# A change to a kernel

A Trainium2 kernel in Tile. Each change is traced through the code before it is run; then its result is given, and at the end why.

## The inputs

From the reference program:

~~~python
kernel_name = 'mk_adj_preln_d4_adj_256_5be0ea'
~~~

The reference program's inputs, by name, type and shape:

~~~text
x: float32 [4096, 256]
adj: int32 [4096, 4096]
L0_gnn_W: float32 [256, 256]
L0_gnn_a: float32 [4, 128]
L1_gnn_W: float32 [256, 256]
L1_gnn_a: float32 [512, 1]
L2_gnn_weights: float32 [4, 256, 64]
L2_gnn_biases: float32 [4, 64]
L2_gnn_phis: float32 [4, 128, 1]
L3_gnn_Wq: float32 [256, 256]
L3_gnn_bq: float32 [256]
L3_gnn_Wk: float32 [256, 256]
L3_gnn_bk: float32 [256]
L3_gnn_Wv: float32 [256, 256]
L3_gnn_bv: float32 [256]
~~~

## The kernel

This version passes the check below. Parts that the changes do not touch are left out, as marked.

~~~python
from contextlib import ExitStack
import concourse.bass as bass
import concourse.tile as tile
from concourse import mybir
from concourse.bass import ts
from concourse.masks import make_identity
from concourse._compat import with_exitstack
F32 = mybir.dt.float32
F16 = mybir.dt.float16
BF16 = mybir.dt.bfloat16
I32 = mybir.dt.int32
AF = mybir.ActivationFunctionType
ALU = mybir.AluOpType
AX = mybir.AxisListType
PSUM = bass.MemoryType.PSUM
DRAM = bass.MemoryType.DRAM
P = 128
D = 256
KC = D // P
IB = 512
SUB = IB // P
JG = 4
EPS = 1e-5
NEG = -(2.0**100)
TO_L3 = 1e4 * 2.0**-100
LAG = 3
U32 = mybir.dt.uint32
F8 = mybir.dt.float8e4
CH = 256
TOPK = 24
CAPS = [
    23, 14, 13, 12, 12, 11, 11, 10, 10, 10, 9, 9, 9, 9, 9, 8,
    8, 8, 8, 7, 7, 7, 7, 6, 6, 6, 6, 5, 5, 5, 4, 3,
]
KEPT = 15
MORE = CAPS[0] - KEPT
MARK = 4096.0
PAIR = D * 8
FAR = -1e30
W = 264
WL = W + TOPK
ORDER = [0, 30] + [b for k in range(1, 15) for b in (k, 30 - k)] + [15, 31]
LATE = [
    (30, 31), (28, 29), (26, 27), (0,), (24, 25), (1,), (2,), (3, 4), (23,), (5, 6), (7, 8),
    (9,), (10, 11), (12, 13), (14,), (15, 16), (17, 18), (19, 20), (21, 22),
]
RING = 36 * 512
AT_ONCE = 8
EARLY = 6
OWN = 2 * D + 12
# ... lines 51 to 56 stand in the diff
        self.ctx, self.tc, self.nc = ctx, tc, tc.nc
        self.x_in, self.adj, self.out = x, adj, out
        self.n = x.shape[0]
        self.nt = self.n // P
    def run(self, w0, a0, w1, a1, w2, b2, phi2, wq, bq, wk, bk, wv, bv):
        tc, nc = self.tc, self.nc
        with ExitStack() as ctx:
            const = self.const = ctx.enter_context(tc.tile_pool(name="s_const", bufs=1))
            self.dram = ctx.enter_context(tc.tile_pool(name="s_dram", bufs=1, space=DRAM))
            self.work = ctx.enter_context(tc.tile_pool(name="s_work", bufs=1))
            nc.scalar.preload_act_table_set("natural_log_exp_and_others")
            E = mybir.EngineType
            with tc.manual_schedule(engines={E.PE, E.DVE, E.Activation, E.SP}):
                self.given = (w1, a1, w2, b2, phi2, wq, bq, wk, bk, wv, bv)
                self.lists(w0, a0)
            return self.layers()
    def constants(self):
        nc, const = self.nc, self.const
        self.ident = const.tile([P, P], F32, name="s_ident")
        make_identity(nc, self.ident)
        self.ident_bf = const.tile([P, P], BF16, name="s_ident_bf")
        nc.vector.tensor_copy(self.ident_bf, self.ident)
        self.mark = const.tile([P, P], BF16, name="s_mark")
        nc.vector.tensor_scalar(self.mark, self.ident, MARK, None, ALU.mult)
        self.below = const.tile([P, P], BF16, name="s_below")
        ones = self.ones = const.tile([P, P], BF16, name="s_ones")
        nc.vector.memset(ones, 1.0)
        nc.vector.memset(self.below, -1.0)
        nc.gpsimd.affine_select(
            out=self.below, in_=self.below, pattern=[[-1, P]], compare_op=ALU.is_ge, fill=0.0,
            base=0, channel_multiplier=1,
        )
        self.eps = const.tile([P, 1], F32, name="s_eps")
        nc.vector.memset(self.eps, EPS)
        self.over = self.const.tile([P, 1], F32, name="s_over_mark")
        nc.vector.memset(self.over, -MARK)
        self.none = self.const.tile([P, 1], F32, name="s_none_n")
        nc.vector.memset(self.none, float(n))
    def load_w(self, name, w):
        w_sb = self.const.tile([P, KC, D], F32, name=f"s_w_{name}")
        if len(w.shape) == 3:
            for c in range(KC):
                self.nc.sync.dma_start(
                    out=w_sb[:, c, :].rearrange("p (h f) -> p h f", h=4),
                    in_=w[:, ts(c, P), :].rearrange("h p f -> p h f"),
                )
        else:
            self.nc.sync.dma_start(out=w_sb, in_=w.rearrange("(c p) f -> p c f", p=P))
        return w_sb
    def extended(self, name, w, a, H, bias=None):
        nc, const = self.nc, self.const
        per = D // H
        we = const.tile([P, KC, W], F32, name=f"s_we_{name}")
        nc.gpsimd.memset(we[:, :, D:W], 0.0)
        if len(w.shape) == 3:
            for c in range(KC):
                nc.sync.dma_start(
                    out=we[:, c, 0:D].rearrange("p (h f) -> p h f", h=4),
                    in_=w[:, ts(c, P), :].rearrange("h p f -> p h f"),
                )
        else:
            nc.sync.dma_start(out=we[:, :, 0:D], in_=w.rearrange("(c p) f -> p c f", p=P))
        ab = self.work.tile([P, 2, H, per], F32, name=f"s_a_{name}", tag="ab", bufs=2)
        for k in range(2):
            nc.sync.dma_start(
                out=ab[:, k], in_=a[:, k * per : (k + 1) * per].partition_broadcast(P)
            )
        be = None
        rows = [(we[:, c, :]) for c in range(KC)]
        if bias is not None:
            be = const.tile([P, W], F32, name=f"s_be_{name}")
            nc.sync.dma_start(
                out=be[:, 0:D].rearrange("p (h f) -> p h f", h=4), in_=bias.partition_broadcast(P)
            )
            rows.append(be)
        yield
        for i, r in enumerate(rows):
            if i and H == 4:
                yield
            for k, at in ((1, D), (0, D + H)):
# ... lines 137 to 141 left out
        yield we, be
    def weights(self):
# ... lines 144 to 146 left out
        next(second)
        third = self.extended("l2", w2, phi2, 4, bias=b2)
        next(third)
# ... lines 150 to 159 left out
        yield
        self.we1, _ = next(second)
        *_, (self.we2, self.be2) = third
        nc.scalar.activation(self.wq, self.wq, AF.Copy, scale=0.125)
        nc.scalar.activation(self.bqkv[:, 0:D], self.bqkv[:, 0:D], AF.Copy, scale=0.125)
        yield
# ... lines 166 to 173 left out
        both = self.pool.tile([P, 2, EARLY, W], F32, name="s_none", tag="g", bufs=4)
        both = both.rearrange("p u k w -> p (u k w)")
# ... lines 176 to 185 left out
    def lists(self, w0, a0):
        tc, nc, nt, n = self.tc, self.nc, self.nt, self.n
        self.ok = self.const.tile([P, 8], F32, name="s_ok")
        nc.vector.memset(self.ok, 1.0)
        with ExitStack() as ctx:
# ... lines 191 to 196 left out
            self.sums = self.pool.tile([P, nt, 4], F32, name="s_sums", bufs=1)
# ... lines 198 to 200 left out
    def scan(self, w0, a0):
        nc, nt, n = self.nc, self.nt, self.n
# ... lines 203 to 206 left out
        def load(upto):
            while state["load"] < min(upto, 4 * nt):
# ... lines 209 to 212 left out
        def cast(upto):
            while state["cast"] < min(upto, 4 * nt):
# ... lines 215 to 218 left out
                nc.scalar.activation(
                    low[r][:, quarter(q)], raw.pop(q), AF.Copy, saturate=False,
                    accum_out=self.sums[:, r, h : h + 1],
# ... lines 222 to 239 left out
        def stats(g):
            norms[g] = self.norms_of(self.pool, xl(g), 4, f"t{g}")
            for k in range(4):
                next(norms[g])
        def roots(g):
            next(norms[g])
        def scaled(g):
            scale[g] = next(norms[g])
        bring(0)
        first = self.extended("l0", w0, a0, 4)
        next(first)
# ... lines 251 to 266 left out
        def run(engine, at):
            for work in todo[engine].pop(at, ()):
                work()
        def table(u):
# ... lines 271 to 282 left out
            yield
# ... lines 284 to 286 left out
            yield
# ... lines 288 to 299 left out
            yield
        made = {}
        def tick(k):
            if k < 2 * groups:
                made[k] = table(k)
            for u in (k, k - 1, k - 2):
                if u in made:
                    next(made[u])
# ... lines 308 to 314 left out
        for j in range(nt // 2):
            plan("act", 8 * j + 8, lambda j=j: self.number(j))
            stages = self.early(j)
            step = lambda stages=stages: next(stages)
# ... lines 319 to 326 left out
        plan("pe", steps + 1, lambda: next(sorting))
        plan("dve", steps + 2, lambda: next(sorting))
# ... lines 329 to 331 left out
        def mark(at):
# ... lines 333 to 338 left out
            if g == 3:
                self.merge(r, cand.pop(r))
# ... lines 341 to 350 left out
        for at in range(8, end + 1):
            if at == steps - 16:
                next(later)
# ... lines 354 to 369 left out
        next(later)
        self.checks()
    def constants(self):
        nc, const, pool = self.nc, self.const, self.pool
        nt, n = self.nt, self.n
# ... lines 375 to 413 left out
        Q = TOPK + 1
        self.num = pool.tile([P, Q], F32, name="s_num", bufs=1)
        nc.gpsimd.iota(
            self.num, pattern=[[-1, Q]], base=TOPK, channel_multiplier=0,
# ... lines 418 to 428 left out
        nc.gpsimd.affine_select(
            out=self.below, in_=self.below, pattern=[[-1, P]], compare_op=ALU.is_ge, fill=0.0,
# ... lines 431 to 461 left out
    def apart(self, j):
        nc = self.nc
        top = self.top.pop(j)
# ... lines 465 to 484 left out
        nc, nt, n = self.nc, self.nt, self.n
# ... lines 486 to 489 left out
    def early(self, j):
# ... lines 491 to 500 left out
        yield
# ... lines 502 to 516 left out
        yield
        nc.vector.tensor_reduce(tot, p.rearrange("p u k h -> p u h k"), AX.X, ALU.add)
        me = pool.tile([P, 2, D], F32, name=f"s_mee_{j}", tag="mee", bufs=2)
        nc.vector.tensor_tensor(
            me.rearrange("p u (h d) -> p u h d", h=H),
# ... lines 522 to 524 left out
        for u in range(2):
            yield
# ... lines 527 to 530 left out
        yield
        acc = self.pp.tile([P, IB], F32, name=f"s_ae_{j}", tag="ps")
        acc = acc.rearrange("p (u d) -> p u d", u=2)
        nc.tensor.matmul(acc, lhsT=self.ident, rhs=me, start=True, stop=False)
        yield
        for k in range(E):
# ... lines 537 to 539 left out
            yield
        nc.scalar.copy(two[:, :, D : 2 * D], acc)
        yield
    def norms_of(self, pool, x, m, name, minus=None):
        nc = self.nc
        mv = pool.tile([P, m, 2], F32, name=f"s_mv_{name}", tag=f"mv{m}", bufs=2)
        for k in range(m):
# ... lines 547 to 549 left out
            if m > 1:
                yield None
# ... lines 552 to 560 left out
        yield None
# ... lines 562 to 571 left out
        yield rn
    def sort(self):
        nc, nt = self.nc, self.nt
# ... lines 575 to 577 left out
        nc.vector.tensor_reduce(edges, self.sums, AX.X, ALU.add)
# ... lines 579 to 581 left out
        Q = TOPK + 1
# ... lines 583 to 585 left out
        hot = lst.tile([P, Q, nt], BF16, name="s_hot", bufs=1)
        nc.vector.tensor_tensor(
            hot, deg.unsqueeze(1).to_broadcast([P, Q, nt]),
            num.unsqueeze(2).to_broadcast([P, Q, nt]), ALU.is_equal,
        )
        hf = hot.rearrange("p q t -> p (q t)")
        parts = [(a, min(a + IB, Q * nt)) for a in range(0, Q * nt, IB)]
# ... lines 593 to 599 left out
        yield
        run = self.ran = wide("s_run")[:, : Q * nt].rearrange("p (q t) -> p q t", q=Q)
        rf = run.rearrange("p q t -> p (q t)")
        place = wide("s_where")[:, : Q * nt]
        for (a, b), bank in zip(parts, total):
# ... lines 605 to 608 left out
        for (a, b), bank in zip(parts, rank):
# ... lines 610 to 612 left out
        nc.vector.tensor_reduce(posf, place.rearrange("p (q t) -> p t q", q=Q), AX.X, ALU.add)
# ... lines 614 to 616 left out
        yield
# ... lines 618 to 633 left out
        nc, nt, ok, found, lst = self.nc, self.nt, self.ok, self.found, self.pool
# ... lines 635 to 650 left out
        nc, tc, nt, n = self.nc, self.tc, self.nt, self.n
# ... lines 652 to 672 left out
    def own_rows(self, i, after=None):
# ... lines 674 to 685 left out
        nc, nt, n, near = self.nc, self.nt, self.n, self.near
# ... lines 687 to 828 left out
    def normed(self, pool, xt, name):
# ... lines 830 to 844 left out
        yield None
        h = pool.tile([P, D], F32, name=f"s_h_{name}", tag="h", bufs=2)
        act(h, xt, AF.Relu, bias=at, scale=r)
        yield h
    def turned(self, pool, h, name):
# ... lines 850 to 856 left out
        yield None
# ... lines 858 to 861 left out
        yield ht
    def bank(self, name):
        if self.groups is None:
            return self.pp.tile([P, IB], F32, tag="ps", name=name)
        k = self.free.pop(0)
# ... lines 867 to 873 left out
    def writes(self, m):
# ... lines 875 to 879 left out
        for o in self.written:
            if o is not self.latest:
                self.tc.declare_no_dep(m.ins, o, reason="TensorE's own, and read in between")
# ... lines 883 to 897 left out
    def covered(self, g, start, size):
        for a, b, some in self.ever:
            if a < start + size and start < b:
                for o in some:
                    self.tc.declare_no_dep(g, o, reason="its block's last is waited for")
    def behind(self, got, product):
        for f in got:
            self.tc.declare_no_dep(product.ins, f, reason="VectorE's products come in between")
        return product
# ... lines 907 to 927 left out
    def layers(self):
        tc, nc, nt = self.tc, self.nc, self.nt
        with ExitStack() as ctx:
            big = self.big = ctx.enter_context(tc.tile_pool(name="s_big", bufs=1))
# ... lines 932 to 938 left out
            self.rows = [rx[:, b, D : D + W] for b in range(nt)]
# ... lines 940 to 942 left out
            self.ring = big.tile([P, RING], F32, name="s_ring")
# ... lines 944 to 970 left out
    def late(self):
        nc, pool, nt, H = self.nc, self.pool, self.nt, 4
        slots = RING // W
        ring = self.ring[:, : slots * W].rearrange("p (k w) -> p k w", w=W)
        todo, held, at, past, got = list(range(len(LATE))), {}, 0, self.past, {}
        exps, sums, behind, turning, rows = {}, {}, {}, {}, {}
# ... lines 977 to 994 left out
        def deliver():
            while pending:
                b = pending.pop(0)
# ... lines 998 to 1001 left out
                self.tc.declare_no_dep(s, group="rows", reason="places differ")
                self.tc.add_to_no_dep_group("rows", s)
                self.told.append(s)
        def fill(i):
            nonlocal at
            deliver()
            while todo and todo[0] <= i + 4:
                m, K = size(todo[0])
                s = (at if at + m * K <= slots else 0) if K else 0
                if any(s < e and b < s + m * K for b, e in held.values()):
                    return
                j = todo.pop(0)
                low, high = s * W, (s + m * K) * W
                ends = [e for a, b, e in past if a < high and low < b]
                past[:] = [(a, b, e) for a, b, e in past if not (a < high and low < b)]
                for u, b in enumerate(LATE[j]):
                    for k in range(K):
                        last[j] = g = take(
                            ring[:, s + u * K + k, :], self.tab[0],
                            self.near[:, b, EARLY + k : EARLY + k + 1],
                        )
                        got.setdefault(j, []).append(g)
                        if u == k == 0:
                            for _, end in ends:
                                self.tc.add_manual_dep(
                                    g, end.name,
                                    mybir.DependencyInfo(
                                        mybir.DependencyClass.Sync, mybir.DependencyReason.DATA
                                    ),
                                    reason="the group's slots are free",
                                )
                        self.covered(g, (s + u * K + k) * W, W)
                last.setdefault(j, last.get(j - 1))
                if j + 2 < len(LATE) and j > 2:
                    self.own_rows(j + 2, last[j - 1])
                held[j] = (s, s + m * K)
                at = s + m * K if K else at
        def gathered(i):
            m, K = size(i)
            return ring[:, held[i][0] : held[i][1], :].rearrange("p (n k) w -> p n k w", n=m)
        def scores(i):
            m, K = size(i)
            if K == 0:
                return
            e = pool.tile([P, 2 * 9 * H], F32, name=f"s_e_0_{i}", tag="e0", bufs=3)
            flat = e[:, : m * (K + 1) * H]
            e = flat.rearrange("p (n k h) -> p n k h", n=m, h=H)
            most, src = part(i, 2 * D, 2 * D + H), part(i, 2 * D + H, 2 * D + 2 * H)
            near = e[:, :, :K, :]
            nc.vector.tensor_tensor(
                near, gathered(i)[:, :, :, D : D + H],
                src.unsqueeze(2).to_broadcast([P, m, K, H]), ALU.add,
            )
            nc.vector.scalar_tensor_tensor(near, near, 0.2, near, ALU.mult, ALU.max)
            nc.scalar.copy(e[:, :, K, :], most)
            by_head = e.rearrange("p n k h -> p n h k")
            top = pool.tile([P, 2, H], F32, name=f"s_m_0_{i}", tag="m0", bufs=3)[:, :m, :]
            nc.vector.tensor_reduce(top, by_head, AX.X, ALU.max)
            nc.vector.tensor_tensor(
                by_head, by_head, top.unsqueeze(3).to_broadcast([P, m, H, K + 1]), ALU.subtract
            )
            p = self.shares[:, ts(self.turns % 2, TOPK * H)][:, : m * (K + 1) * H]
            self.turns += 1
            nc.scalar.activation(p, flat, AF.Exp)
            exps[i] = p.rearrange("p (n k h) -> p n k h", n=m, h=H)
        def weigh(i):
# ... lines 1068 to 1070 left out
            me = pool.tile([P, 2, D], F32, name=f"s_me_0_{i}", tag="me0", bufs=4)[:, :m, :]
# ... lines 1072 to 1074 left out
            else:
                p = exps.pop(i)
# ... lines 1077 to 1086 left out
            nc.vector.tensor_tensor(
                by_heads(me), by_heads(early),
                share.unsqueeze(3).to_broadcast([P, m, H, D // H]), ALU.mult,
            )
            if K == 0:
                sums[i] = me
                return
            acc = self.pacc.tile([P, 2, D], F32, tag="acc", name=f"s_acc_0_{i}")[:, :m, :]
            nc.tensor.matmul(acc, lhsT=self.ident, rhs=me, start=True, stop=False)
            g, some = gathered(i), []
            for u in range(m):
                for k0 in range(0, K, AT_ONCE):
# ... lines 1099 to 1105 left out
                    self.covered(scaled.ins, (held[i][0] + u * K + k0) * W, (k1 - k0) * W)
# ... lines 1107 to 1112 left out
            sums[i] = acc
            start, end = held[i]
            past.append((start * W, end * W, (some[:-1], some[-1])))
            self.ever.append((start * W, end * W, some[:-1]))
        def settle(i):
            m, _ = size(i)
            xt, acc = part(i, 0, D), sums.pop(i)
# ... lines 1120 to 1122 left out
            yield
            nc.vector.scalar_tensor_tensor(ex, ex, 0.0, xt, ALU.min, ALU.add)
            nc.vector.scalar_tensor_tensor(xt, acc, 0.0, ex, ALU.max, ALU.add)
            norm = self.norms_of(pool, xt if m > 1 else xt[:, 0, :], m, f"0_{i}", self.minus)
            for _ in range(m if m > 1 else 0):
                next(norm)
            next(norm)
            yield
            rn = next(norm)
# ... lines 1132 to 1141 left out
            yield
# ... lines 1143 to 1147 left out
            yield
# ... lines 1149 to 1154 left out
            yield
        steps = {}
        def go_on(i):
            if 0 <= i < len(LATE):
                if i not in steps:
                    steps[i] = settle(i)
                next(steps[i])
        for i in range(len(LATE) + 3):
            fill(i)
# ... lines 1164 to 1167 left out
            if i < len(LATE):
                scores(i)
# ... lines 1170 to 1173 left out
            if i < len(LATE):
                weigh(i)
                del held[i]
            go_on(i - 1)
        deliver()
    def layer(self, l):
        nc, nt, vs = self.nc, self.nt, {}
        wide = (W, WL, W, 2 * D)[l]
        slots = RING // wide
        ring = self.ring[:, : slots * wide].rearrange("p (k w) -> p k w", w=wide)
        todo, held, at = list(ORDER), {}, 0
# ... lines 1185 to 1187 left out
        def next_in_line(i):
            nonlocal last
# ... lines 1190 to 1193 left out
        def fill(i):
            nonlocal at
            while todo and nt - len(todo) <= i + AHEAD:
# ... lines 1197 to 1201 left out
                if any(s < e and b < s + room for b, e in held.values()) or (
                    l == 3 and len(held) > 3
                ):
                    return
                todo.pop(0)
                if l == 3:
                    vs[j] = self.pool.tile([P, D], F32, name=f"s_vself_{j}", tag="vself", bufs=5)
                    nc.sync.dma_start(out=vs[j], in_=self.tab[3][ts(j, P), D:])
                ends = [
                    e for a, b, e in past if a < (s + room) * wide and s * wide < b
                ]
                past[:] = [
                    (a, b, e) for a, b, e in past if not (a < (s + room) * wide and s * wide < b)
                ]
                for k in range(K):
                    at_k = self.near[:, j, k : k + 1]
                    g = self.fetch(ring[:, s + k, :], self.tab[l], at_k).ins
                    next_in_line(g)
                    self.got.setdefault((l, j), []).append(g)
                    if k == 0:
                        for _, last in ends:
                            self.tc.add_manual_dep(
                                g, last.name,
                                mybir.DependencyInfo(
                                    mybir.DependencyClass.Sync, mybir.DependencyReason.DATA
                                ),
                                reason="the block's slots are free",
                            )
                    self.covered(g, (s + k) * wide, wide)
                    for told in self.told:
                        self.tc.add_manual_dep(
                            g, told.name,
                            mybir.DependencyInfo(
                                mybir.DependencyClass.Sync, mybir.DependencyReason.DATA
                            ),
                            reason="every row",
                        )
                    self.told = []
                if more:
                    g = self.fetch(ring[:, s + KEPT, :], self.tab[l], self.far).ins
                    next_in_line(g)
                    self.got[l, j].append(g)
                    self.covered(g, (s + KEPT) * wide, wide)
                held[j] = (s, s + room)
                self.base[j] = s * wide
                at = s + room if K else at
        sums, behind, turning, flipped, rows = {}, {}, {}, {}, {}
        self.spot, signals, when = None, {}, {}
        def told_by(i, others, step):
            if step in signals:
                for o in others:
                    self.tc.declare_no_dep(i, o, reason="the step's last sum stands behind it")
                self.tc.add_manual_dep(
                    i, signals[step].name,
                    mybir.DependencyInfo(
                        mybir.DependencyClass.Sync, mybir.DependencyReason.DATA
                    ),
                    reason="the step's last sum stands behind what is read",
                )
        def settle(c):
            behind[c] = self.settle(l, c, sums.pop(c), made)
            for _ in range(2):
                next(behind[c])
        def room(k):
            if len(self.free) < k:
                upto("flip", done["norm"] - 1)
                upto("third", done["product"] - 1)
        def norm(d):
            if l < 3:
                room(1)
                turning[d] = self.turned(self.pool, next(behind.pop(d)), f"{l + 1}_{d}")
                next(turning[d])
                when["turn", d] = now, self.wrote
        def flip(d):
            if d in turning:
                flipped[d] = next(turning.pop(d))
                step, wrote = when["turn", d]
                if step < now:
                    told_by(self.read_by, wrote, step)
        def product(d):
            if l < 3:
                spot = self.spot is not None and self.owed.get(self.spot[1]) == 1
                room(1 if l == 1 or spot else 2)
                if d not in flipped:
                    upto("flip", done["product"])
                self.wrote = []
                rows[d] = self.advance(l + 1, d, flipped.pop(d), made)
                next(rows[d])
                when["row", d] = now, self.wrote
        def third(d):
# ... lines 1292 to 1298 stand in the diff
            while made and (len(made) > 1 or todo == []):
                i = self.send(*made.pop(0)).ins
# ... lines 1301 to 1353 stand in the diff
        G = self.slots(l, b)
        K = CAPS[b]
        more = b == 0
        e = pool.tile([P, TOPK, H], F32, name=f"s_e_{l}_{b}", tag="e", bufs=3)
        ek = e[:, : K + 1, :].rearrange("p k h -> p (k h)")
        if l < 3:
            src = mine[:, D + H : D + 2 * H]
            if l == 1:
                nc.scalar.activation(e[:, :G, 0], g[:, :G, D], AF.Identity, bias=src)
                nc.scalar.activation(e[:, K, :], mine[:, D : D + H], AF.Identity, bias=src)
            else:
                first = nc.vector.tensor_tensor(e[:, K, :], mine[:, D : D + H], src, ALU.add)
                nc.vector.tensor_tensor(
                    e[:, :G, :], g[:, :G, D : D + H],
                    src.unsqueeze(1).to_broadcast([P, G, H]), ALU.add,
                )
            if l == 1:
                self.mutual(b, g)
                nc.scalar.copy(self.near[:, b, 0:G], g[:, :G, WL - 1])
            if more:
                self.more_scores(l, mine, g[:, KEPT, :], e)
            slope = 0.01 if l == 1 else 0.2
            steep = nc.vector.scalar_tensor_tensor(ek, ek, slope, ek, ALU.mult, ALU.max)
            if l == 2:
                self.tc.declare_no_dep(steep.ins, first.ins, reason="another sum comes after it")
        else:
            q = self.shares[:, IB - D :]
            nc.scalar.copy(q, mine[:, 0:D])
            nc.scalar.copy(e[:, K, :], self.eself[:, b, :])
            for k0 in range(0, G, AT_ONCE):
                m = min(AT_ONCE, G - k0)
                kq = g[:, k0 : k0 + m, 0:D]
                scaled = nc.vector.tensor_tensor(
                    kq, kq, q.unsqueeze(1).to_broadcast([P, m, D]), ALU.mult
                )
                self.covered(scaled.ins, self.base[b] + k0 * self.wide, m * self.wide)
                nc.vector.tensor_reduce(
                    e[:, k0 : k0 + m, :], kq.rearrange("p k (h d) -> p k h d", h=4), AX.X, ALU.add
                )
            nc.vector.tensor_tensor(
                e[:, :G, :], e[:, :G, :],
                self.away[:, b, :G].unsqueeze(2).to_broadcast([P, G, 4]), ALU.add,
            )
            if more:
                self.more_scores(l, mine, g[:, KEPT, :], e)
        by_head = e[:, : K + 1, :].rearrange("p k h -> p h k")
        top = pool.tile([P, H], F32, name=f"s_m_{l}_{b}", tag="m", bufs=3)
        p = self.shares[:, ts(self.turns % 2, TOPK * H)].rearrange("p (k h) -> p k h", h=H)
        if l == 1:
            nc.vector.tensor_reduce(top, by_head, AX.X, ALU.max, negate=True)
            tot = pool.tile([P, H], F32, name=f"s_t_{l}_{b}", tag="t", bufs=3)
            nc.scalar.activation(ek, ek, AF.Exp, bias=top, accum_out=tot)
            return e, p, tot
        nc.vector.tensor_reduce(top, by_head, AX.X, ALU.max)
        nc.vector.tensor_tensor(
            by_head, by_head, top.unsqueeze(2).to_broadcast([P, H, K + 1]), ALU.subtract
        )
        nc.scalar.activation(p[:, : K + 1, :].rearrange("p k h -> p (k h)"), ek, AF.Exp)
        return p, p, None
    def mutual(self, b, g):
        nc, pool = self.nc, self.pool
        K = self.slots(1, b)
        eq = pool.tile([P, CAPS[0], TOPK - 1], BF16, name=f"s_eq_{b}", tag="eq", bufs=1)
        nc.vector.tensor_scalar(
            eq[:, :K, :], g[:, :K, W : WL - 1], self.own_f[:, b : b + 1], None, ALU.is_equal
        )
        self.seen.append(
            nc.vector.tensor_reduce(self.has[:, b, :K], eq[:, :K, :], AX.X, ALU.max).ins
        )
    def weigh(self, l, b, me, g, made):
        nc, pool = self.nc, self.pool
        H = 1 if l == 1 else 4
        G = self.slots(l, b)
        K = CAPS[b]
        more = b == 0
        exps, p, tot = made
        whole = lambda v: v[:, : K + 1, :].rearrange("p k h -> p h k")
        if tot is None:
            tot = pool.tile([P, H], F32, name=f"s_t_{l}_{b}", tag="t", bufs=3)
            nc.vector.tensor_reduce(tot, whole(p), AX.X, ALU.add)
# ... lines 1434 to 1444 left out
        mev = pool.tile([P, D], F32, name=f"s_me_{l}_{b}", tag="me", bufs=3)
        own = nc.vector.tensor_tensor(
            mev.rearrange("p (h d) -> p h d", h=H), me.rearrange("p (h d) -> p h d", h=H),
            p[:, K, :].unsqueeze(2).to_broadcast([P, H, D // H]), ALU.mult,
        )
        if more:
            rows = self.more_rows(l, p, g[:, KEPT, :])
            some.append(
                self.behind(self.got[l, b], nc.tensor.matmul(
                    acc[:, 0, :], lhsT=self.to_row, rhs=rows, start=False, stop=False
                )).ins
            )
        step = 2 if b in ORDER[-2:] else AT_ONCE
        for k0 in range(0, G, step):
            m = min(step, G - k0)
            v = g[:, k0 : k0 + m, v0 : v0 + D].rearrange("p k (h d) -> p k h d", h=H)
            scaled = nc.vector.tensor_tensor(
                v, v, p[:, k0 : k0 + m, :].unsqueeze(3).to_broadcast([P, m, H, D // H]), ALU.mult
            )
            self.covered(scaled.ins, self.base[b] + k0 * self.wide, m * self.wide)
            k = k0
            while k < k0 + m:
                n = min(2, k0 + m - k) if some else 1
                some.append(
                    self.behind(self.got.get((l, b), ()), nc.tensor.matmul(
                        acc[:, 0:n, :], lhsT=self.ident, rhs=g[:, k : k + n, v0 : v0 + D],
                        start=False, stop=False,
                    )).ins
                )
                k += n
        last = nc.tensor.matmul(
            acc[:, 0, :], lhsT=self.ident, rhs=mev, start=False, stop=True
        ).ins
        self.tc.declare_no_dep(last, own.ins, reason="the slots' products come after it")
        self.read = (some, last)
        return acc
    def settle(self, l, b, acc, made):
        nc, pool = self.nc, self.pool
        xt = self.x[b]
        yield None
        if l == 3:
            tag = ("out", "kv")[ORDER.index(b) % 2]
            wide_as = 2 * D if tag == "kv" else D
            y = pool.tile([P, wide_as], F32, name=f"s_out_{b}", tag=tag, bufs=3)[:, 0:D]
            nc.vector.tensor_reduce(y, acc.rearrange("p u d -> p d u"), AX.X, ALU.add)
            made.append((self.out, self.own(b), y))
            yield None
            return
        s = nc.vector.tensor_reduce(xt, acc.rearrange("p u d -> p d u"), AX.X, ALU.add)
        self.tc.declare_no_dep(
            s.ins, self.took_x.pop(b).ins, reason="the sum's last product comes after it"
        )
        yield from self.normed(pool, xt, f"{l + 1}_{b}")
    def advance(self, l, b, ht, made):
        nc, pool = self.nc, self.pool
        xt = self.x[b]
        name = f"{l}_{b}"
        mine = self.rows[b]
        if l == 2:
            short = b in ORDER[-2:]
            ps = self.times(ht, self.we2, W, name, None if short else self.be2)
            of_row = self.lent
            yield
            self.give(of_row)
            if short:
                i = nc.vector.tensor_tensor(mine, ps, self.be2, ALU.add)
            else:
                i = nc.scalar.copy(mine, ps)
            self.reads.append(i.ins)
            nc.sync.dma_start(out=self.tab[2][ts(b, P), :], in_=mine)
        else:
            ps = self.times(ht, self.wkv, 2 * D, f"kv{name}")
            of_kv = self.lent
            spot, self.spot = self.spot, None
            if spot is not None and self.owed.get(spot[1]) == 1:
                of_q, spot = spot[1], spot[0]
                self.owed[of_q] += 1
                ps_q = self.times(ht, self.wq, D, f"q{name}", None, spot)
            else:
                ps_q = self.times(ht, self.wq, D, f"q{name}")
                of_q = self.lent
            yield
            self.give(of_kv)
            self.give(of_q)
            kv = pool.tile([P, 2 * D], F32, name=f"s_kv_{b}", tag="kv", bufs=3)
            i = nc.vector.tensor_tensor(kv, ps, self.bqkv[:, D:], ALU.add)
            self.reads.append(i.ins)
            nc.sync.dma_start(out=self.tab[3][ts(b, P), :], in_=kv)
# ... lines 1533 to 1538 stand in the diff
                kv[:, 0:D].rearrange("p (h d) -> p h d", h=4), ALU.mult,
            )
            nc.vector.tensor_reduce(self.eself[:, b, :], qk, AX.X, ALU.add)
            for k, v in ((0, q), (1, kv[:, 0:D])):
                junk = pool.tile([P, D], F32, name=f"s_sq_{b}_{k}", tag="sq", bufs=1)
                nc.scalar.activation(
                    junk, v, AF.Square, accum_out=self.norms[:, k, b : b + 1]
                )
    def symmetric(self):
        nc, ok = self.nc, self.ok[:, 4:5]
        all_of = nc.vector.scalar_tensor_tensor(
            self.has, self.away[:, :, : CAPS[0]], 1.0 / FAR, self.has, ALU.mult, ALU.max
        )
        for i in self.seen[:-1]:
            self.tc.declare_no_dep(all_of.ins, i, reason="the last of them is waited for")
        nc.vector.tensor_reduce(self.both[:, 0:1], self.has, AX.XY, ALU.min)
        nc.vector.tensor_reduce(ok, self.both, AX.X, ALU.min)
        nc.vector.tensor_scalar(ok, ok, 0.5, None, ALU.is_ge)
    def verdict(self):
        nc, pool, ok = self.nc, self.work, self.ok
        nm = pool.tile([P, 2], F32, name="s_nm")
        nc.vector.tensor_reduce(nm, self.norms, AX.X, ALU.max)
        low = pool.tile([P, 1], F32, name="s_okmin")
        nc.vector.tensor_reduce(low, ok, AX.X, ALU.min)
        tr = self.bank("s_tr")
        for k, v in enumerate((nm[:, 0:1], nm[:, 1:2], low)):
            nc.tensor.transpose(tr[0:1, ts(k, P)], v, self.ident)
        r = pool.tile([1, 4], F32, name="s_r")
        nc.vector.tensor_reduce(
            r[:, 0:2], tr[0:1, : 2 * P].rearrange("o (k p) -> o k p", k=2), AX.X, ALU.max
        )
        nc.vector.tensor_reduce(r[:, 2:3], tr[0:1, 2 * P : 3 * P], AX.X, ALU.min)
        nc.vector.tensor_tensor(r[:, 0:1], r[:, 0:1], r[:, 1:2], ALU.mult)
        nc.vector.tensor_scalar(r[:, 0:1], r[:, 0:1], BOUND * BOUND, None, ALU.is_le)
        nc.vector.tensor_tensor(r[:, 0:1], r[:, 0:1], r[:, 2:3], ALU.mult)
        bad = pool.tile([1, 1], I32, name="s_bad")
        nc.vector.tensor_scalar(bad, r[:, 0:1], -1.0, 1.0, ALU.mult, ALU.add)
        return nc.values_load(bad[0:1, 0:1], min_val=0, max_val=1)
class Net:
    def __init__(self, ctx, tc, x, adj, out):
        self.tc, self.nc, self.out = tc, tc.nc, out
        nc = self.nc
        self.n = x.shape[0]
        self.nt = self.n // P
        self.nb = self.n // IB
        const = ctx.enter_context(tc.tile_pool(name="const", bufs=1))
        self.const = const
        self.big = ctx.enter_context(tc.tile_pool(name="big", bufs=1))
        self.dram = ctx.enter_context(tc.tile_pool(name="dram", bufs=1, space=DRAM))
        self.pacc = ctx.enter_context(tc.tile_pool(name="pacc", bufs=4, space=PSUM))
        self.pp = ctx.enter_context(tc.tile_pool(name="pp", bufs=4, space=PSUM))
        self.ident = const.tile([P, P], F32, name="ident")
        make_identity(nc, self.ident)
        self.ident_bf = const.tile([P, P], BF16, name="ident_bf")
        nc.vector.tensor_copy(self.ident_bf, self.ident)
        self.ident_h = const.tile([P, P], F16, name="ident_h")
        nc.vector.tensor_copy(self.ident_h, self.ident)
        self.off_diag = const.tile([P, P], BF16, name="off_diag")
        nc.vector.tensor_scalar(self.off_diag, self.ident, -1.0, 1.0, ALU.mult, ALU.add)
        self.sel = const.tile([8, 8, P], F32, name="sel")
        nc.vector.tensor_copy(
            self.sel, self.ident[:8, :8].unsqueeze(2).to_broadcast([8, 8, P])
        )
        self.x = self.big.tile([P, self.nt, D], F32, name="x_sb")
        for b in range(self.nb):
            nc.sync.dma_start(
                out=self.x[:, ts(b, SUB), :],
                in_=x[ts(b, IB), :].rearrange("(t p) d -> p t d", p=P),
            )
        self.mask = self.dram.tile([self.n, self.n], BF16, name="mask_d")
        self.mask_t = self.dram.tile([self.n, self.n], BF16, name="mask_t_d")
        self.load_masks(adj)
    def psum(self, name):
        return self.pp.tile([P, IB], F32, tag="ps", name=name)
    def load_masks(self, adj):
        nc, tc = self.nc, self.tc
        per = 8
        with tc.tile_pool(name="mload", bufs=2) as pool:
            for b in range(self.nb):
                cols = pool.tile([P, self.nt, IB], BF16, name=f"mcols_{b}", tag="mcols")
# ... lines 1619 to 1638 left out
        nc, nt = self.nc, self.nt
# ... lines 1640 to 1680 left out
    def rows(self, pool, cols, b, k, name):
# ... lines 1682 to 1685 left out
        r = pool.tile([8, IB], F32, name=f"row_{name}_{b}", tag="rows", bufs=2)
# ... lines 1687 to 1726 left out
    def graph_attention(self, name, w, a, heads, slope, bias=None, elu=False, loops=False):
        nc, tc, nt, n = self.nc, self.tc, self.nt, self.n
        H = heads
        per = D // H
        with ExitStack() as ctx:
# ... lines 1732 to 1741 left out
            with tc.tile_pool(name=f"max_{name}", bufs=1) as mp:
                drow = mp.tile([P, H, n], F32, name=f"drow_{name}")
                with tc.tile_pool(name=f"prep_{name}", bufs=1) as pool:
                    w_sb = pool.tile([P, KC, D], F32, name=f"w_{name}")
                    if H == 4 and len(w.shape) == 3:
# ... lines 1747 to 1762 left out
                    for g in range(self.nb):
# ... lines 1764 to 1789 left out
                        r = self.rows(pool, dst, g, H, f"d{name}")
# ... lines 1791 to 1818 left out
            for b in range(self.nb):
                r = self.rows(pool, ab, b, 2 * H, f"ab{name}")
# ... lines 1821 to 1878 left out
    def dot_attention(self, wq, bq, wk, bk, wv, bv):
        nc, tc, nt, n, nb = self.nc, self.tc, self.nt, self.n, self.nb
        scale = 1.0 / 8.0
        with ExitStack() as ctx:
# ... lines 1883 to 1961 left out
            for b in range(nb):
                q = heads_of(b)
                r = self.rows(pool, neg_max, b, 4, "nm")
# ... lines 1965 to 1972 left out
                def weigh():
                    j, h, p = waiting.pop(0)
                    nc.tensor.matmul(
                        acc[h][:65, :], lhsT=v4[:, j, h, :], rhs=p,
                        start=(j == 0), stop=(j == nt - 1),
                    )
                for j0 in range(0, nt, JG):
# ... lines 1980 to 1988 left out
                    for j in range(j0, j0 + JG):
                        for h in range(4):
# ... lines 1991 to 2003 left out
                            if len(waiting) > LAG:
                                weigh()
                while waiting:
                    weigh()
# ... lines 2008 to 2030 left out
def kernel(**inputs):
# ... lines 2032 to 2038 left out
    for name in _INS:
        a = _np.ascontiguousarray(inputs[name])
        arrays[f"in_{name}_dram"] = a
        args.append(
            nc.dram_tensor(
                f"in_{name}_dram", a.shape, _mybir.dt.from_np(a.dtype), kind="ExternalInput"
            ).ap()
        )
    args.append(
        nc.dram_tensor(
            "out_0_dram", inputs["x"].shape, _mybir.dt.float32, kind="ExternalOutput"
# ... lines 2050 to 2055 left out
~~~

## The check

Each version is built for the chip and then run in the instruction-level simulator with its race detector on. The run must end, and the outputs must be finite and agree with the reference within bounds. A version can fail by a data race, a semaphore race, a deadlock, NaN or inf, wrong values, a read of memory that it has not written, or a refusal by the build. The simulator fills memory that was never written with NaN and refuses most reads of bytes that still belong to an earlier tile. Tile gives a tile its slot at its first write; tiles of one tag take their slots in the order in which the code first writes them, while other ready work may be reordered; a deadlock over slots is found when the kernel is built.

## Change 1, to the kernel above

~~~diff
--- before.py
+++ after.py
@@ -51,6 +51,8 @@
 ROW = OWN + TOPK + 4
 RAW = 6
 AHEAD = 4
+SHORT = 4
+LAGS = [(1, 2, 2), (1, 2, 3), (1, 2, 3), (1, 2, 4), (1, 3, 4), (2, 3, 5)]
 BOUND = 4900.0
 class Sparse:
     def __init__(self, ctx, tc, x, adj, out):
@@ -1292,7 +1294,7 @@
             if l < 3:
                 step, wrote = when["row", d]
                 self.reads = []
-                next(rows.pop(d), None)
+                next(rows[d], None)
                 if step < now:
                     for i in self.reads:
                         told_by(i, wrote, step)
@@ -1301,53 +1303,89 @@
                 next_in_line(i)
                 self.tc.declare_no_dep(i, group="results", reason="places differ")
                 self.tc.add_to_no_dep_group("results", i)
-        stages = {"settle": settle, "norm": norm, "flip": flip, "product": product, "third": third}
+        def rest(d):
+            next(rows.pop(d), None)
+        stages = {
+            "settle": settle, "norm": norm, "flip": flip, "product": product, "third": third,
+            "rest": rest,
+        }
         done = {name: 0 for name in stages}
         def upto(name, k):
             while done[name] <= k:
                 stages[name](ORDER[done[name]])
                 done[name] += 1
-        for i in range(nt):
-            now = i
-            left = nt - 1 - i
-            if l == 3:
-                S = 1 if left < 3 else 2
-                N = F = Q = S + 1
-                T = N
-            else:
-                S = 1 if left < 5 else 2
-                N = 2 if left < 4 else 3
-                Q = 2 if left < 2 else 3 if left < 4 else 4 if left < 6 else 5
-                F, T = max(N, Q - 1), Q + 1
-            fill(i)
-            if (l, i) == (2, 4):
-                self.symmetric()
+        block = lambda i: ring[:, held[ORDER[i]][0] : held[ORDER[i]][1], :]
+        scored = {}
+        def score(i):
             b = ORDER[i]
-            upto("norm", i - N)
-            upto("product", i - Q)
-            g = ring[:, held[b][0] : held[b][1], :]
-            p = self.scores(l, b, self.rows[b], g)
-            if l == 3:
-                upto("third", i - T)
-            sums[b] = self.weigh(l, b, vs.pop(b) if l == 3 else self.rows[b][:, 0:D], g, p)
+            scored[i] = self.scores(l, b, self.rows[b], block(i))
+        def weigh(i):
+            b = ORDER[i]
+            me = vs.pop(b) if l == 3 else self.rows[b][:, 0:D]
+            sums[b] = self.weigh(l, b, me, block(i), scored.pop(i))
             start, end = held.pop(b)
             past.append((start * wide, end * wide, self.read))
             self.ever.append((start * wide, end * wide, self.read[0]))
             if l < 3:
                 signals[i] = self.read[1]
-            upto("settle", i - S)
-            if l < 3:
+        def shape(i):
+            upto("norm", i)
+            upto("flip", i)
+            upto("product", i)
+        for i in range(nt):
+            now = i
+            left = nt - 1 - i
+            fill(i)
+            if (l, i) == (2, 4):
+                self.symmetric()
+            if l == 3:
+                S = 1 if left < 3 else 2
+                score(i)
+                upto("third", i - S - 1)
+                weigh(i)
+                upto("settle", i - S)
+            elif left >= SHORT:
+                S, N, Q = LAGS[min(left - SHORT, len(LAGS) - 1)]
+                F, T = max(N, Q - 1), Q + 1
+                upto("norm", i - N)
+                upto("product", i - Q)
+                score(i)
+                weigh(i)
+                upto("settle", i - S)
                 upto("flip", i - F)
                 upto("third", i - T)
-        now = nt
-        upto("norm", nt - 2)
-        upto("third", nt - 3)
-        upto("product", nt - 2)
-        upto("settle", nt - 1)
-        upto("norm", nt - 1)
-        upto("third", nt - 2)
-        upto("product", nt - 1)
-        upto("third", nt - 1)
+                upto("rest", i - T)
+            elif left > 0:
+                upto("norm", i - 2)
+                upto("product", i - 2)
+                score(i)
+                upto("settle", i - 1)
+                upto("flip", done["norm"] - 1)
+                weigh(i)
+                shape(i - 1)
+                upto("third", i - 2)
+                if left > 1:
+                    upto("settle", i)
+                    upto("norm", i)
+                upto("rest", i - 3)
+            else:
+                score(i)
+                upto("settle", i - 1)
+                weigh(i)
+                upto("third", i - 2)
+                upto("rest", i - 3)
+                shape(i - 1)
+                upto("settle", i)
+                upto("norm", i)
+                upto("third", i - 1)
+                shape(i)
+                upto("third", i)
+                upto("rest", i)
+        if l == 3:
+            now = nt
+            upto("third", nt - 3)
+            upto("settle", nt - 1)
+            upto("third", nt - 1)
     def scores(self, l, b, mine, g):
         nc, pool = self.nc, self.pool
         H = 1 if l == 1 else 4
@@ -1533,6 +1571,7 @@
             q = mine[:, 0:D]
             i = nc.vector.tensor_tensor(q, ps_q, self.bqkv[:, 0:D], ALU.add)
             self.reads.append(i.ins)
+            yield
             qk = pool.tile([P, 4, 64], F32, name=f"s_qk_{b}", tag="qk", bufs=2)
             nc.vector.tensor_tensor(
                 qk, q.rearrange("p (h d) -> p h d", h=4),
~~~

### Trace

1. The diff, in order.
 - Constants: `SHORT = 4` and a six-row `LAGS` table.
 - `third`: `next(rows[d], None)` replaces the pop, so the row generator stays in `rows`.
 - New stage `rest(d)` pops `rows` and advances it once more.
 - Helpers `block`, `scored`, `score`, `weigh` and `shape(i)` (norm, flip, product up to i).
 - The step loop is split four ways: `l == 3`; `left >= SHORT`; the short tail `left` 3..1, with settle before `weigh` and `shape(i - 1)` after it; and the last step.
 - The drain after the loop is kept for l = 3 only.
 - `advance`: a `yield` after `q` is written, before `qk`, `eself` and the Square norms. It touches tags kv (3), qk (2), sq (1).

2. Are generators resumed the right number of times? For l = 1, `advance(2, ...)` has one yield. `product` takes it, `third` ends it with default None, and `rest` calls `next` on the finished generator with default None. For l = 2, `product` stops at the first yield, `third` runs to the new yield after `self.reads.append(i.ins)`, and `rest` runs the tail. `told_by` still sees both reads of PSUM. The counts fit.

3. Does every stage find its input? With nt = 32, at i = 27 (left 4, lags 1,2,2, F = 2, T = 3): norm 25, product 25, settle 26, flip 25, third 24, rest 24.
 - i = 28: norm 26; product 26 pulls flip 26 through `if d not in flipped`; score 28; settle 27; weigh 28; shape 27; third 26; settle 28; norm 28; rest 25.
 - i = 29: norm and product 27 are already done; score 29; flip 28 through `upto("flip", done["norm"] - 1)`; weigh 29; shape 28; third 27; settle 29; norm 29; rest 26.
 - i = 30: score; flip 29; weigh; shape 29; third 28; rest 27.
 - i = 31: score; settle 30; weigh; third 29; rest 28; shape 30; settle 31; norm 31; third 30; shape 31; third 31; rest 31.

 No key is missing, and `rows` is popped only in `rest`, always after `third`.

4. Can delayed `rest` block tag kv (bufs=3)? The worst case uses `room`, which runs `upto("third", done["product"] - 1)`. At i = 28, norm 28 can pull third 27 while rest stands at 24, so kv 25, 26, 27 are live: three. At i = 29 rest is at 25, and norm 29 can pull third 28: kv 26, 27, 28. At i = 31 rest is at 28 when third 31 comes: kv 29, 30, 31. Three slots suffice.

5. Layer 3: `norm`, `flip` and `product` do nothing there, so their removal is harmless. Settle reaches 31, and then `third` sends what remains, since `todo == []`. Every `made` entry leaves.

6. Which waits depend on the order of stages? `told_by(i, others, step)` does two things when `step in signals`. It declares no dependency from the reader `i` to each of `others`, the recorded writes. It then adds a Sync edge to `signals[step]`, for the reason "the step's last sum stands behind what is read". `signals[i] = self.read[1]` is the final matmul of `weigh` for step i. The replacement is sound only if the recorded writes precede that matmul on TensorE, where matmuls complete in program order by the Trainium skill's tensor-engine page, or if another wait orders the reader behind the writes.

7. In the old loop both writers, `upto("norm", i - N)` and `upto("product", i - Q)`, stood before `self.weigh(...)`. The old drain used `now = nt`, and a write recorded there is never read at a larger `now`. The steady branch of the new loop keeps norm and product ahead of `weigh(i)`, so that part closes.

8. Does the short tail keep it? At i = 28, `weigh(28)` runs first and sets `signals[28]`. After it, `upto("norm", i)` runs norm 28: `next(turning[d])` issues the transposes and `when["turn", d] = now, self.wrote` records step 28. At i = 29, `flip` for that block finds `step = 28 < now = 29` and calls `told_by(self.read_by, wrote, 28)`. The reader loses its edges to the transposes and gains one to the last sum of step 28. That sum stands in front of the transposes on TensorE, so waiting for it says nothing of them.

9. Could another wait order this pair? Between norm 28 and flip 28 the printed calls are rest 25, fill 29, norm and product 27 (no-ops), score 29 and settle 28 (no-op). None issues a TensorE instruction behind the transposes whose completion the reader's engine could have observed. The gathers of `fill` do not wait for those transposes in any printed line. Scores read the ring and `self.rows[b]`, where row 29 comes from the preceding layer. A wait on settle 28's accumulator reaches only `signals[28]`. The input `h` being ready also precedes the transposes. The pair is left open.

10. The same fault on products: at i = 28, `shape(27)` runs product 27 after `weigh(28)`, recorded as step 28. Its `third` is due at i = 29, unless `room` pulls it forward. With 28 < 29, each read in `self.reads` drops its edge to the product's matmuls and waits for `signals[28]`, also issued earlier. Here `weigh(29)` lies between and might give an indirect order; the flip case does not need it. Steps 29 and 30 repeat the pattern: norm 29 is written after `weigh(29)` and flipped at step 30.

11. The bodies of `turned` and `writes`, which fill `self.read_by` and `self.wrote`, are left out. The printed call passes them as the reader and its writers, and the stated reason matches that reading. If `wrote` omitted the last transpose, the edge could survive, but then the added Sync edge would serve no purpose.

12. Last-step check: at i = 31, norms and products 30 and 31 come after `weigh(31)`, but their readers run at the same `now`, so `step < now` is false and natural edges remain. Product 29, recorded at step 30 after `weigh(30)`, is read by third 29 at step 31 and repeats step 10's pattern.

13. Weighing: generators, slots and the output drain hold. The fault is the false stand-in signal in the tail of layers 1 and 2, first met in layer 1 at flip 28. A PSUM bank is read with nothing ordering the read behind the TensorE transposes that fill it. The race detector looks at ordering, so it should report this even if values happened to be right. The forecast is a data race.

Verdict before the run: it fails with a data race (chance of passing: 9 in 100).

### Result

The version failed with a data race.

~~~text
PsumBankConflict: PSUM bank conflict (core 0): Activation READ(s_bank_1_4982) and the earlier PE WRITE(s_bank_1_4982) both use PSUM bank 4, partitions 0-31, and nothing orders them: the earlier instruction is PE instruction #1654 and engine Activation is only synchronized with PE instructions through #1649.
Prior Instruction I-7286 :  PE Matmult out=[dt.float32@s_bank_1_4982_set+128:[[512, 128], [1, 128]]] in=[dt.float32@s_ident_83_set:[[128, 128], [1, 128]], dt.float32@s_h_2_14_7282_set+128:[[256, 128], [1, 128]]] start_tensor_calc=True stop_tensor_calc=True is_transpose=True tile_size=(128, 128) tile_position=(0, 0) 
Current Instruction I-7299 : ACT TensorCopy out=[dt.float32@s_ht_2_14_7284_set:[[256, 128], [1, 256]]] in=[dt.float32@s_bank_1_4982_set:[[512, 128], [1, 256]]]  update:S[Activation_49]++1
~~~

## Trying a fix

Steps 8 and 10 found it. `s_h_2_14` is block 14, place 28 of `ORDER`; its transpose is PE instruction #1654, while Activation, reading `s_bank_1_4982` into `s_ht_2_14_7284`, is synchronized only through #1649. Both `when` records must name the first last sum issued after their writes, so both are mended.

~~~diff
--- before.py
+++ after.py
@@ -1274,5 +1274,5 @@
                 turning[d] = self.turned(self.pool, next(behind.pop(d)), f"{l + 1}_{d}")
                 next(turning[d])
-                when["turn", d] = now, self.wrote
+                when["turn", d] = now + (now in signals), self.wrote
         def flip(d):
             if d in turning:
@@ -1290,5 +1290,5 @@
                 rows[d] = self.advance(l + 1, d, flipped.pop(d), made)
                 next(rows[d])
-                when["row", d] = now, self.wrote
+                when["row", d] = now + (now in signals), self.wrote
         def third(d):
             if l < 3:
~~~

A write recorded after `signals[28]` exists now carries step 29. Its flip at step 29 fails `step < now` and keeps its natural edges; a reader at step 30 would wait for `signals[29]`, issued behind the write. Steady steps record as before, and the stage order stays. The risk is another declared-away edge in the unprinted bank or normalisation code that assumed the old tail order, hidden so far by this report. A pass is more likely than not. Chance of passing: 77 in 100.

The patched version passed the check.

The message names the turn record's fault, and the pass bears it out and shows that no further race was reported in that run of the patched version. Both hunks ran together, so it does not show whether a race of the row record stood behind the reported one. The patched version was not run on a chip. The patch cures the fault: the tail's real edges stay, and the stages stay where the change put them. It gives up only the stand-in wait for those reads. No run tested the `when["row", d]` hunk alone, so it is not proven; the printed code shows no third record to mend.

## Why change 1 failed

The rule comes from the code: the stand-in sum must come after the writes whose edges it replaces, unless another wait orders the reader behind them. The original kernel has the same `told_by`, but its writers ran before `self.weigh`, and its drain used `now = nt`, so no later step read those records.

A chip could be harmed (not run): the PSUM page says a TensorE write and a ScalarE read meeting in one bank and quadrant raise `PSUM_COLLISION`, mostly with wrong data read.

The trace in hindsight. The forecast was right. Step 8 decided it, naming the reported pair. Step 9's claim that nothing in between orders the pair is confirmed by the message. Step 11 rested on the left-out bodies of `turned` and `writes`; the report supports its reading for the transposes. The second exposure, in steps 10 and 12 (products 27 to 29), is not reported, and no run shows whether it would race. In the patched version product 27 is recorded as 29, so `third` 27 at step 29 keeps its real edges. The slot count of step 4 fits the patched version, which keeps the same stage order.

To carry over. When stages move across the instruction that serves as a stand-in signal for dropped dependencies, check for each recorded write that the signal chosen by its step number is issued after that write on the same engine, or that another wait orders the reader behind the write.
